# Parallel transformer block: causal attention plus 4-bit gated feed-forward, with residual

A Trainium2 kernel in Tile, and a series of changes to it. Each change is traced through the code, then its result is given.

The kernel normalises 16 token tiles, transposes them into `xnT` and projects queries, keys and values. It then walks causal attention pair of heads by pair: `score_rows` and `maxima` find row maxima for a later pair while `score_cols`, `add_scores`, `exponentials` and `attend` finish the current one, two entries behind through `pending`. Negated maxima are split into three BF16 pieces in `parts`, transposed into `negs` and added to the scores by a matmul. The accumulators `avs`, the projections and some transposes share two one-slot PSUM tags, `m0` and `m1`, and `spare` names the one that the newest `avs` tile does not use. A second phase applies the output projection, decodes 4-bit weights in `piece`, and adds the gated feed-forward into `acc`; tile releases and the code order under `tc.manual_schedule()` order the engines.

## The inputs

The reference program's inputs, by name, type and shape:

~~~text
L0_attn_hidden_states: float32 [1, 2048, 512]
L0_attn_w_qkv: float32 [1536, 512]
L0_attn_w_o: float32 [512, 512]
L0_ffn_gate_W_packed: int32 [4096, 256]
L0_ffn_gate_scales: float32 [4096, 16]
L0_ffn_up_W_packed: int32 [4096, 256]
L0_ffn_up_scales: float32 [4096, 16]
L0_ffn_down_W_packed: int32 [512, 2048]
L0_ffn_down_scales: float32 [512, 128]
~~~

## The kernel

This version passes the check below.

~~~python
import math
from contextlib import ExitStack
import concourse.bass as bass
import concourse.tile as tile
from concourse import mybir
from concourse._compat import with_exitstack
from concourse.masks import make_causal_mask, make_identity
F16 = mybir.dt.float16
BF16 = mybir.dt.bfloat16
F32 = mybir.dt.float32
F32R = mybir.dt.float32r
I32 = mybir.dt.int32
AF = mybir.ActivationFunctionType
ALU = mybir.AluOpType
AX = mybir.AxisListType
PSUM = bass.MemoryType.PSUM
P = 128
S = 2048
H = 512
HEADS = 16
D = H // HEADS
NT = S // P
TB = 512
NTB = S // TB
NK = H // P
NOG = H // P
NP = HEADS // 2
FF = 4096
GN = 512
NG = FF // GN
NC = GN // P
EPS = 1e-5
MASKED = -3.0e38
GELU_A = math.sqrt(0.044715)
GELU_B = 0.7978845608028654
SPLIT = 2.0**-12
HIGH = 0xFFFFF000 - (1 << 32)
HIGH_SCALE = (1.0 + SPLIT) / 4.0
MIXED_SCALE = -0.25 / SPLIT
STEPS = NTB * (NTB + 1) * 2
@with_exitstack
def block_kernel(
    ctx: ExitStack,
    tc: tile.TileContext,
    x: bass.AP,
    w_qk: bass.AP,
    w_v: bass.AP,
    w_o: bass.AP,
    packed: bass.AP,
    scales: bass.AP,
    out: bass.AP,
):
    nc = tc.nc
    const = ctx.enter_context(tc.tile_pool(name="const", bufs=1))
    ident = const.tile([P, P], F32, tag="ident", name="ident")
    make_identity(nc, ident)
    mask_qk = const.tile([P, TB], F32, tag="mask_qk", name="mask_qk")
    nc.vector.memset(mask_qk[:, : TB - P], 0.0)
    make_causal_mask(nc, mask_qk[:, TB - P :], mask_val=MASKED)
    ident_h = const.tile([P, P], BF16, tag="ident_h", name="ident_h")
    nc.vector.tensor_copy(ident_h, ident)
    ones_h = const.tile([P, P], BF16, tag="ones_h", name="ones_h")
    nc.vector.memset(ones_h, 1.0)
    ones = const.tile([P, D], F32, tag="ones", name="ones")
    nc.vector.memset(ones, 1.0)
    late = ctx.enter_context(tc.tile_pool(name="late", bufs=1, side="right"))
    aT = [
        [late.tile([P, TB], F32, tag=f"aT{og}_{b}", name=f"aT{og}_{b}") for b in range(NTB)]
        for og in range(NOG)
    ]
    norm_stack = ExitStack()
    norm = norm_stack.enter_context(tc.tile_pool(name="norm", bufs=1, side="right"))
    xnT = [norm.tile([P, NK, TB], F32, tag=f"xnT{b}", name=f"xnT{b}") for b in range(NTB)]
    with (
        tc.manual_schedule(),
        tc.tile_pool(name="small", bufs=4) as small,
        tc.tile_pool(name="wa", bufs=2) as wa,
        tc.tile_pool(name="vals", bufs=1) as vals,
        tc.tile_pool(name="qk", bufs=9) as qkp,
        tc.tile_pool(name="tops", bufs=6) as topsp,
        tc.tile_pool(name="neg", bufs=8) as negp,
        tc.tile_pool(name="probs", bufs=4) as probs,
        tc.tile_pool(name="sums", bufs=5) as sump,
        tc.tile_pool(name="clip", bufs=2) as clipp,
        tc.tile_pool(name="ps_s", bufs=3, space=PSUM) as ps_s,
        tc.tile_pool(name="ps_t", bufs=3, space=PSUM) as ps_t,
        tc.tile_pool(name="ps_m", bufs=1, space=PSUM) as ps_m,
    ):
        turn = [0]
        def spare(dtype, name):
            i = (turn[0] + 1) % 2
            return ps_m.tile([P, TB], dtype, tag=f"m{i}", name=name)
        v = [vals.tile([P, 4, H], F32, tag=f"v{b}", name=f"v{b}") for b in range(NTB)]
        parts = [vals.tile([P, 4, P], BF16, tag=f"parts{i}", name=f"parts{i}") for i in range(4)]
        for i in range(4):
            nc.gpsimd.memset(parts[i], 0.0)
        def load_qk(og):
            w = wa.tile([P, NK, 2, P], F32, tag="wqk", name=f"wqk{og}")
            nc.sync.dma_start(out=w, in_=w_qk[og].rearrange("p (k a o) -> p k a o", k=NK, a=2))
            return w
        qT, kT = {}, {}
        def project(og, b, which):
            for _ in project_halves(og, b, which):
                pass
        def project_halves(og, b, which):
            w = wqk[og]
            ps = spare(F32, f"ps_qk{og}_{b}_{which}")
            for k in range(NK):
                nc.tensor.matmul(
                    ps,
                    lhsT=w[:, k, which, :],
                    rhs=xnT[b][:, k, :],
                    start=(k == 0),
                    stop=(k == NK - 1),
                )
                if k == 1:
                    yield
            t = qkp.tile([P, TB], F32, tag=f"qk{which}", name=f"qk{which}_{og}_{b}")
            (qT, kT)[which][og, b] = t
            if which == 0:
                nc.scalar.activation(t, ps, AF.Copy, scale=1.0 / math.sqrt(D))
            else:
                nc.scalar.copy(t, ps)
            yield
        units, steps = [], []
        for qb in range(NTB):
            units += [(qb, i, c) for i in range(4) for c in range(qb)]
            units += [(qb, i, qb) for i in reversed(range(4))]
            steps += [(qb, kt) for kt in range(4 * qb + 4)]
        left = {(p, qb): 4 * (qb + 1) for p in range(NP) for qb in range(NTB)}
        tops, negs = {}, {}
        def rows_of(p, h):
            j = 2 * (p % 2) + h
            return slice(D * j, D * (j + 1))
        def tile_of(pool, name):
            return pool.tile([P, TB], F32, tag="s" if pool is ps_s else "t", name=name)
        def score_rows(p, n, pool):
            qb, i, c = units[n]
            w = TB if c < qb else (i + 1) * P
            tiles = []
            for h in range(2):
                rows = rows_of(p, h)
                ps = tile_of(pool, f"ps_s{p}_{n}_{h}")
                nc.tensor.matmul(
                    ps[:, :w],
                    lhsT=qT[p // 2, qb][rows, i * P : (i + 1) * P],
                    rhs=kT[p // 2, c][rows, :w],
                    start=True,
                    stop=True,
                )
                tiles.append(ps)
            return tiles
        def maxima(p, n, tiles):
            qb, i, c = units[n]
            if (p, qb) not in tops:
                tops[p, qb] = topsp.tile([P, 4, 2, NTB], F32, tag="tops", name=f"tops{p}_{qb}")
            w = TB if c < qb else (i + 1) * P
            for h, ps in enumerate(tiles):
                top = tops[p, qb][:, i, h, c : c + 1]
                if c == qb:
                    nc.vector.tensor_tensor_reduce(
                        ps[:, :w], ps[:, :w], mask_qk[:, TB - w :], 1.0, MASKED,
                        ALU.add, ALU.max, top,
                    )
                else:
                    nc.vector.tensor_reduce(top, ps[:, :w], AX.X, ALU.max)
            left[p, qb] -= 1
            if left[p, qb] == 0:
                split(p, qb)
        due, tick = [], [0]
        def split(p, qb):
            negm = negp.tile([P, 4, 2], F32, tag="negm", name=f"negm{p}_{qb}")
            nc.vector.tensor_reduce(
                negm, tops[p, qb][:, :, :, : qb + 1], AX.X, ALU.max, negate=True
            )
            buf = parts[2 * (p % 2) + qb % 2]
            part = buf.rearrange("p i (h w) -> p i h w", h=4)[:, :, 2 * (p % 2) : 2 * (p % 2) + 2]
            for j in range(3):
                nc.gpsimd.tensor_copy(part[:, :, :, j], negm)
                if j < 2:
                    nc.gpsimd.tensor_tensor(negm, negm, part[:, :, :, j], ALU.subtract)
            due.append((tick[0] + 3, p, qb, buf))
        def rows_from_parts():
            _, p, qb, buf = due.pop(0)
            og, half = p // 2, slice(64 * (p % 2), 64 * (p % 2 + 1))
            if p < 2:
                pt = ps_t.tile([P, TB], BF16, tag="t", name=f"pm{p}_{qb}")
            else:
                pt = spare(BF16, f"pm{p}_{qb}")
            for i in range(4):
                nc.tensor.transpose(pt[:, i * P : (i + 1) * P], buf[:, i, :], ident_h)
            if (og, qb) not in negs:
                negs[og, qb] = negp.tile([P, TB], BF16, tag="neg", name=f"neg{og}_{qb}")
            nc.scalar.copy(negs[og, qb][half], pt[half])
        def rows_when_due():
            if due and tick[0] >= due[0][0]:
                rows_from_parts()
            tick[0] += 1
        def score_cols(p, n, pool):
            qb, kt = steps[n]
            c0 = max(0, kt - 4 * qb) * P
            tiles = []
            for h in range(2):
                first = rows_of(p, h).start
                rows = slice(first, first + 3)
                ps = tile_of(pool, f"ps_t{p}_{n}_{h}")
                nc.tensor.matmul(
                    ps[:, c0:],
                    lhsT=ones_h[rows, :],
                    rhs=negs[p // 2, qb][rows, c0:],
                    start=True,
                    stop=False,
                )
                tiles.append(ps)
            return tiles
        def add_scores(p, n, tiles):
            qb, kt = steps[n]
            c0 = max(0, kt - 4 * qb) * P
            for h, ps in enumerate(tiles):
                rows = rows_of(p, h)
                nc.tensor.matmul(
                    ps[:, c0:],
                    lhsT=kT[p // 2, kt // 4][rows, (kt % 4) * P : (kt % 4 + 1) * P],
                    rhs=qT[p // 2, qb][rows, c0:],
                    start=False,
                    stop=True,
                )
        def exponentials(p, n, tiles):
            qb, kt = steps[n]
            c0 = max(0, kt - 4 * qb) * P
            prob = probs.tile([P, 2, TB], F32, tag="prob", name=f"prob{p}_{n}")
            if kt < 4 * qb:
                for h, ps in enumerate(tiles):
                    nc.scalar.activation(prob[:, h, :], ps, AF.Exp)
                return prob
            clip = clipp.tile([P, 2, P], F32, tag="clip", name=f"clip{p}_{n}")
            for h, ps in enumerate(tiles):
                nc.scalar.activation(clip[:, h], ps[:, c0 : c0 + P], AF.Relu, scale=-1.0)
                if c0 + P < TB:
                    nc.scalar.activation(prob[:, h, c0 + P :], ps[:, c0 + P :], AF.Exp)
            diag = prob[:, :, c0 : c0 + P]
            nc.scalar.activation(diag, clip, AF.Exp, scale=-1.0)
            nc.gpsimd.affine_select(
                out=diag,
                in_=diag,
                compare_op=ALU.is_ge,
                fill=0.0,
                base=0,
                pattern=[[0, 2], [1, P]],
                channel_multiplier=-1,
            )
            return prob
        avs, sums = {}, {}
        def attend(p, n, prob):
            qb, kt = steps[n]
            if kt == 0:
                turn[0] = (NTB * p + qb) % 2 if p < NP - 2 else p % 2
                avs[p, qb] = ps_m.tile([P, TB], F32, tag=f"m{turn[0]}", name=f"av{p}_{qb}")
            av = avs[p, qb]
            c0 = max(0, kt - 4 * qb) * P
            for h in range(4):
                head = 2 * p + h % 2
                nc.tensor.matmul(
                    av[D * h : D * (h + 1), c0:],
                    lhsT=v[kt // 4][:, kt % 4, D * head : D * (head + 1)] if h < 2 else ones,
                    rhs=prob[:, h % 2, c0:],
                    start=(kt == 0),
                    stop=(kt == 4 * qb + 3),
                )
            if kt == 4 * qb + 3:
                full.append((p, qb))
        full, invert = [], []
        def keep_attention():
            p, qb = full.pop(0)
            av = avs[p, qb]
            og, half = p // 2, slice(64 * (p % 2), 64 * (p % 2 + 1))
            if p % 2 == 0:
                sums[og, qb] = sump.tile([P, TB], F32, tag="sums", name=f"sums{og}_{qb}")
            nc.scalar.copy(aT[og][qb][half], av[:64])
            nc.vector.tensor_copy(sums[og, qb][half], av[64:])
            if p % 2 == 1:
                invert.extend((og, qb, i) for i in range(4))
        def normalize_attention():
            og, qb, i = invert.pop(0)
            part = sums[og, qb][:, i * P : (i + 1) * P]
            nc.vector.reciprocal(part, part)
            dst = aT[og][qb][:, i * P : (i + 1) * P]
            nc.gpsimd.tensor_tensor(dst, dst, part, ALU.mult)
        wqk = {0: None}
        with (
            tc.tile_pool(name="x", bufs=1) as xp,
            tc.tile_pool(name="xn", bufs=2) as xnp,
        ):
            xs = []
            for t in range(NT):
                xt = xp.tile([P, H], F32, tag=f"x{t % 8}", name=f"x{t}")
                nc.sync.dma_start(out=xt, in_=x[t * P : (t + 1) * P, :])
                xs.append(xt)
                if t == 3:
                    wqk[0] = load_qk(0)
                    wv = xp.tile([P, NK, H], F32, tag="wv", name="wv")
                    nc.sync.dma_start(out=wv, in_=w_v.rearrange("p (k o) -> p k o", k=NK))
            wqk[1] = load_qk(1)
            mvs, rstds = {}, {}
            def statistics(b):
                mv = small.tile([P, 4, 2], F32, tag="mv", name=f"mv{b}")
                for i in range(4):
                    st = small.tile([P, 6], F32, tag="st", name=f"st{b}_{i}")
                    nc.vector.bn_stats(st, xs[4 * b + i])
                    nc.vector.bn_aggr(mv[:, i, :], st)
                ve = small.tile([P, 4], F32, tag="ve", name=f"ve{b}")
                nc.vector.tensor_scalar(ve, mv[:, :, 1], EPS, None, ALU.add)
                sd = small.tile([P, 4], F32, tag="sd", name=f"sd{b}")
                nc.scalar.activation(sd, ve, AF.Sqrt)
                q = small.tile([P, 4], F32, tag="q", name=f"q{b}")
                nc.vector.reciprocal(q, sd)
                nc.vector.tensor_tensor(q, q, ve, ALU.mult)
                nc.vector.tensor_tensor(q, q, sd, ALU.add)
                nc.vector.tensor_scalar(q, q, 0.5, None, ALU.mult)
                rstd = small.tile([P, 4], F32, tag="rstd", name=f"rstd{b}")
                nc.vector.reciprocal(rstd, q)
                mvs[b], rstds[b] = mv, rstd
            xns = {}
            def normalize(b, i):
                xn = xnp.tile([P, NK, 8, 16], F32, tag="xn", name=f"xn{b}_{i}")
                nc.vector.tensor_scalar(
                    xn,
                    xs[4 * b + i].rearrange("p (b r k) -> p k r b", b=16, r=8),
                    mvs[b][:, i, 0:1],
                    rstds[b][:, i : i + 1],
                    ALU.subtract,
                    ALU.mult,
                )
                xns[b, i] = xn
            def flip(b, i):
                pt = ps_m.tile([P, TB], F32, tag=f"m{i % 2 if b == 0 else 0}", name=f"ptx{b}_{i}")
                xn = xns.pop((b, i))
                for k in range(NK):
                    nc.tensor.transpose(
                        pt[:, k * P : (k + 1) * P], xn[:, k].rearrange("p r b -> p (r b)"), ident
                    )
                nc.scalar.copy(
                    xnT[b][:, :, i * P : (i + 1) * P],
                    pt.rearrange("p (k t) -> p k t", k=NK),
                )
            def value_halves(t):
                ps = ps_m.tile([P, H], F32, tag="m0", name=f"ps_v{t}")
                for k in range(NK):
                    nc.tensor.matmul(
                        ps,
                        lhsT=xnT[t // 4][:, k, (t % 4) * P : (t % 4 + 1) * P],
                        rhs=wv[:, k, :],
                        start=(k == 0),
                        stop=(k == NK - 1),
                    )
                    if k == 1:
                        yield
                nc.scalar.copy(v[t // 4][:, t % 4, :], ps)
                yield
            statistics(0)
            for i in range(4):
                normalize(0, i)
                flip(0, i)
            later = [(1, b, which) for b in range(NTB) for which in range(2)]
            n = 0
            for b in range(NTB):
                if b + 1 < NTB:
                    statistics(b + 1)
                    normalize(b + 1, 0)
                project(0, b, 0)
                project(0, b, 1)
                for i in range(4):
                    if b + 1 < NTB:
                        flip(b + 1, i)
                    full_width = [value_halves(4 * b + i)] * 2
                    if b >= 2:
                        full_width += [project_halves(*later.pop(0))] * 2
                    for j in range(b + 1):
                        rows_when_due()
                        tiles = [score_rows(0, n, ps_s), score_rows(1, n, ps_t)]
                        for p in range(2):
                            maxima(p, n, tiles[p])
                        if j == 0 and i < 3 and b + 1 < NTB:
                            normalize(b + 1, i + 1)
                        n += 1
                        for _ in range(-(-len(full_width) // (b + 1 - j))):
                            next(full_width.pop(0))
        pending, waiting = [], False
        for m in range((NP - 2) * STEPS):
            p, n = divmod(m, STEPS)
            ahead = p + 3 if p % 2 == 0 else p + 1
            og, own = p // 2, m % (2 * STEPS)
            rows_when_due()
            ps = score_cols(p, n, ps_t)
            ps_max = score_rows(ahead, n, ps_s)
            add_scores(p, n, ps)
            if len(pending) == 2:
                attend(*pending.pop(0))
            prob = exponentials(p, n, ps)
            maxima(ahead, n, ps_max)
            if waiting:
                keep_attention()
            waiting = bool(full)
            pending.append((p, n, prob))
            qb, kt = steps[n]
            if invert and kt < 4 * qb:
                normalize_attention()
            if og > 0 and og + 1 < NOG and own in (1, 2, 6, 8, 16, 18):
                i = (1, 2, 6, 8, 16, 18).index(own)
                project(og + 1, i // 2 + 1, i % 2)
            if og + 2 < NOG and own in (76, 78):
                project(og + 2, 0, (own - 76) // 2)
            if og + 2 < NOG and own == 20:
                wqk[og + 2] = load_qk(og + 2)
        while due:
            rows_from_parts()
        for n in range(STEPS):
            two = [score_cols(NP - 2, n, ps_t), score_cols(NP - 1, n, ps_s)]
            for i in range(2):
                add_scores(NP - 2 + i, n, two[i])
            for _ in range(2):
                attend(*pending.pop(0))
            for i in range(2):
                pending.append((NP - 2 + i, n, exponentials(NP - 2 + i, n, two[i])))
            while full:
                keep_attention()
            if invert:
                normalize_attention()
        while pending:
            attend(*pending.pop(0))
        while full:
            keep_attention()
        while invert:
            normalize_attention()
    lmp = ctx.enter_context(tc.tile_pool(name="lm", bufs=1, reuse_waits="tile"))
    accp = ctx.enter_context(tc.tile_pool(name="acc", bufs=1, reuse_waits="tile"))
    wdp = ctx.enter_context(tc.tile_pool(name="wd", bufs=2, reuse_waits="tile"))
    stage = ctx.enter_context(tc.tile_pool(name="stage", bufs=3, reuse_waits="tile"))
    tp = ctx.enter_context(tc.tile_pool(name="deq", bufs=2, reuse_waits="tile"))
    gup = ctx.enter_context(tc.tile_pool(name="gu", bufs=4, reuse_waits="tile"))
    ps_f = ctx.enter_context(tc.tile_pool(name="ps_f", bufs=8, space=PSUM))
    def bank(name):
        return ps_f.tile([P, TB], F32, tag="f", name=name)
    W = 2 * P
    def load_words(g, m, j):
        words = packed[g].rearrange("p (m c n) -> p m c n", m=3, c=2)[:, m]
        scale = scales[g].rearrange("b (m n) -> b m n", m=3)[:, m]
        pk = stage.tile([P, W], I32, tag="pk", name=f"pk{g}_{m}_{j}")
        if m < 2:
            cols = slice(j * P, (j + 1) * P)
            nc.sync.dma_start(out=pk.rearrange("p (c n) -> p c n", c=2), in_=words[:, :, cols])
        else:
            cols = slice((j % 2) * W, (j % 2 + 1) * W)
            nc.sync.dma_start(out=pk, in_=words[:, j // 2, cols])
        n = cols.stop - cols.start
        sc = stage.tile([P, W], F32, tag="sc", name=f"sc{g}_{m}_{j}")
        for r in range(8):
            nc.sync.dma_start(out=sc[16 * r : 16 * (r + 1), :n], in_=scale[:, cols])
        return pk, sc
    gu, wd = {}, {}
    def piece(g, m, j, staged):
        key = f"{g}_{m}_{j}"
        pk, sc = staged
        code = tp.tile([P, W], I32, tag="code", name=f"code{key}")
        nc.vector.tensor_scalar(code, pk, 0xFF, None, ALU.bitwise_and)
        yield 0.29
        spread = tp.tile([P, W], I32, tag="spread", name=f"spread{key}")
        nc.vector.scalar_tensor_tensor(
            spread, code, 12, code, ALU.logical_shift_left, ALU.bitwise_or
        )
        yield 0.43
        y = tp.tile([P, W], I32, tag="code", name=f"y{key}")
        nc.vector.tensor_scalar(
            y, spread, 9, 0x0E000E00, ALU.logical_shift_left, ALU.bitwise_and
        )
        yield 0.29
        nc.vector.tensor_scalar(y, y, 0x40004000, None, ALU.bitwise_or)
        yield 0.29
        nc.vector.tensor_scalar(
            spread, spread, 12, 0x80008000 - (1 << 32), ALU.logical_shift_left, ALU.bitwise_and
        )
        yield 0.29
        y16 = y.bitcast(F16)
        mag = tp.tile([P, W], I32, tag="mag", name=f"mag{key}")
        mag16 = mag.bitcast(F16)
        nc.vector.tensor_scalar(mag16, y16, 4.0, -4.0, ALU.min, ALU.add)
        yield 0.29
        nc.vector.tensor_tensor(mag16, mag16, y16, ALU.add)
        yield 0.43
        nc.vector.tensor_tensor(mag, mag, spread, ALU.bitwise_or)
        if m == 2:
            cols = slice((j % 2) * W, (j % 2 + 1) * W)
            for nib in range(2):
                c = 2 * (j // 2) + nib
                if (g, c) not in wd:
                    wd[g, c] = wdp.tile([P, H], F32, tag=f"wd{nib}", name=f"wd{g}_{c}")
                codes = mag16.rearrange("p (n nib) -> p nib n", nib=2)[:, nib]
                nc.gpsimd.tensor_tensor(wd[g, c][:, cols], codes, sc, ALU.mult)
            yield 0.43
            return
        w = tp.tile([P, NK, P], F32, tag="w", name=f"w{key}")
        for c in range(2):
            nc.gpsimd.tensor_tensor(
                w[:, 2 * c : 2 * c + 2],
                mag16.rearrange("p (c n nib) -> p c nib n", c=2, nib=2)[:, c],
                sc[:, :P].unsqueeze(1).to_broadcast([P, 2, P]),
                ALU.mult,
            )
        yield 0.43
        yield None
        parts = gup.tile([P, 3, NK, P], F32R, tag="gu", name=f"gu{key}")
        high = tp.tile([P, NK, P], F32, tag="high", name=f"high{key}")
        nc.vector.tensor_scalar(high.bitcast(I32), w.bitcast(I32), HIGH, None, ALU.bitwise_and)
        nc.gpsimd.tensor_tensor(parts[:, 1], w, high, ALU.subtract)
        nc.scalar.activation(parts[:, 2], high, AF.Copy, scale=SPLIT)
        nc.scalar.copy(parts[:, 0], high)
        nc.gpsimd.tensor_tensor(
            parts[:, 2], parts[:, 2].bitcast(F32), parts[:, 1].bitcast(F32), ALU.subtract
        )
        gu[g, m, j] = parts
        yield 0.43
    pieces = [(0, 0, 0), (0, 1, 0), (0, 2, 0)]
    for g in range(NG):
        for j in range(0, NC, 2):
            pieces += [(g, 0, j + 1), (g, 1, j + 1), (g, 2, j + 1)]
            h, i = (g, j + 2) if j + 2 < NC else (g + 1, 0)
            if h < NG:
                pieces += [(h, 0, i), (h, 1, i), (h, 2, i)]
    staged = []
    def fetch():
        if pieces:
            staged.append((pieces[0], load_words(*pieces.pop(0))))
    def weights():
        rest, made = None, 0
        while True:
            if made < limit[0]:
                key, words = staged.pop(0)
                ops = piece(*key, words)
                for i, cost in enumerate(ops):
                    if cost is None:
                        break
                    yield cost
                    if i == 3 and rest is not None:
                        yield from rest
                        rest = None
                fetch()
                made += 1
                if key[1] < 2:
                    rest = ops
            else:
                if rest is not None:
                    yield from rest
                    rest = None
                yield None
    work = weights()
    budget, limit = [0.0], [3]
    def advance(us):
        budget[0] = min(budget[0] + us, us + 0.3)
        while budget[0] > 0:
            cost = next(work)
            if cost is None:
                return
            budget[0] -= cost
    def need(made):
        while not made():
            assert next(work) is not None
    lm = [lmp.tile([P, 2, NK, TB], F32R, tag=f"lm{b}", name=f"lm{b}") for b in range(NTB)]
    xh = {}
    def end(rest):
        if rest is not None:
            for _ in rest:
                pass
    def token_rest(b, k):
        x, low, mixed = xnT[b][:, k], lm[b][:, 0, k], lm[b][:, 1, k]
        high = tp.tile([P, TB], F32, tag="high", name=f"highx{b}_{k}")
        nc.vector.tensor_scalar(high.bitcast(I32), x.bitcast(I32), HIGH, None, ALU.bitwise_and)
        nc.gpsimd.tensor_tensor(low, x, high, ALU.subtract)
        yield
        nc.vector.scalar_tensor_tensor(
            mixed, high, SPLIT, low.bitcast(F32), ALU.mult, ALU.subtract
        )
        nc.scalar.activation(low, low.bitcast(F32), AF.Copy, scale=1.0 / SPLIT)
    def token_high(b, k):
        xh[b, k] = late.tile([P, TB], F32R, tag=f"aT{k}_{b}", name=f"xh{b}_{k}")
        nc.vector.scalar_tensor_tensor(
            xh[b, k], lm[b][:, 0, k].bitcast(F32), -SPLIT, xnT[b][:, k], ALU.mult, ALU.add
        )
    with tc.manual_schedule():
        wo = []
        for og in range(0, NOG, 2):
            t = gup.tile([P, 3, NK, P], F32, tag="gu", name=f"wo{og}")
            for i in range(2):
                wo.append(t[:, i].rearrange("p k o -> p (k o)"))
                nc.sync.dma_start(out=wo[og + i], in_=w_o[og + i])
        acc = [accp.tile([P, H], F32, tag=f"acc{t}", name=f"acc{t}") for t in range(NT)]
        for t in range(NT):
            nc.sync.dma_start(out=acc[t], in_=x[t * P : (t + 1) * P, :])
            if t in (1, 2, 3):
                fetch()
        tokens = None
        for t in range(NT):
            po = bank(f"po{t}")
            for og in range(NOG):
                nc.tensor.matmul(
                    po,
                    lhsT=aT[og][t // 4][:, (t % 4) * P : (t % 4 + 1) * P],
                    rhs=wo[og],
                    start=(og == 0),
                    stop=(og == NOG - 1),
                )
            nc.vector.tensor_tensor(acc[t], acc[t], po, ALU.add)
            end(tokens)
            tokens = token_rest(t // 4, t % 4)
            next(tokens)
            if t >= 4:
                token_high(t // 4 - 1, t % 4)
            if t >= 3:
                advance(0.9)
        need(lambda: (0, 0, 0) in gu and (0, 1, 0) in gu)
        end(tokens)
        for k in range(NK):
            token_high(NTB - 1, k)
        norm_stack.close()
        ip = ctx.enter_context(
            tc.tile_pool(name="inter", bufs=10, side="right", reuse_waits="tile")
        )
        ep = ctx.enter_context(tc.tile_pool(name="elem", bufs=2, side="right", reuse_waits="tile"))
        def combine(ps, dst, name):
            t = ep.tile([P, TB], F32, tag="t", name=f"t{name}")
            nc.scalar.activation(t, ps[0], AF.Copy, scale=HIGH_SCALE)
            nc.vector.scalar_tensor_tensor(dst, ps[1], MIXED_SCALE, t, ALU.mult, ALU.add)
        def products(g, m, j, b):
            ps = [bank(f"gu{g}_{m}_{j}_{b}_{i}") for i in range(2)]
            parts = gu[g, m, j]
            for k in range(NK):
                for dst, i, mov, start, stop in (
                    (ps[0], 0, xh[b, k], k == 0, False),
                    (ps[0], 1, lm[b][:, 0, k], False, k == NK - 1),
                    (ps[1], 2, lm[b][:, 1, k], k == 0, k == NK - 1),
                ):
                    nc.tensor.matmul(dst, lhsT=parts[:, i, k], rhs=mov, start=start, stop=stop)
            return ps
        inters = {}
        def gate_and_up(g, j, b):
            name = f"{g}_{j}_{b}"
            need(lambda: (g, 0, j) in gu and (g, 1, j) in gu)
            ps = products(g, 0, j, b)
            down()
            gate = ep.tile([P, TB], F32, tag="gate", name=f"gate{name}")
            combine(ps, gate, f"g{name}")
            e = ep.tile([P, TB], F32, tag="e", name=f"e{name}")
            nc.scalar.activation(e, gate, AF.Square, scale=GELU_A)
            advance(0.5)
            nc.vector.scalar_tensor_tensor(e, e, 1.0, gate, ALU.add, ALU.mult)
            nc.scalar.activation(e, e, AF.Tanh, scale=GELU_B)
            add()
            ps = products(g, 1, j, b)
            down()
            nc.vector.scalar_tensor_tensor(gate, e, 1.0, gate, ALU.add, ALU.mult)
            advance(0.8)
            inter = ip.tile([P, TB], F32, tag="inter", name=f"inter{name}")
            combine(ps, inter, f"u{name}")
            nc.vector.scalar_tensor_tensor(inter, gate, 0.5, inter, ALU.mult, ALU.mult)
            inters[g, j, b] = inter
            if j % 2 == 1:
                downs.extend((g, j, 4 * b + i) for i in range(4))
            add()
            advance(1.4)
        downs, adds = [], []
        def down():
            if not downs:
                return
            g, j, t = downs.pop(0)
            po = bank(f"pd{g}_{j}_{t}")
            for c in (j - 1, j):
                nc.tensor.matmul(
                    po,
                    lhsT=inters[g, c, t // 4][:, (t % 4) * P : (t % 4 + 1) * P],
                    rhs=wd[g, c],
                    start=(c == j - 1),
                    stop=(c == j),
                )
            adds.append((g, j, t, po))
        def add():
            if not adds:
                return
            g, j, t, po = adds.pop(0)
            nc.vector.scalar_tensor_tensor(acc[t], po, 0.25, acc[t], ALU.mult, ALU.add)
            if (g, j) == (NG - 1, NC - 1):
                nc.sync.dma_start(out=out[t * P : (t + 1) * P, :], in_=acc[t])
        for g in range(NG):
            for j in range(NC):
                for b in range(NTB):
                    limit[0] = min(3 * (NC * g + j + 2), 3 * NC * NG)
                    gate_and_up(g, j, b)
        while downs:
            down()
            add()
def _arranged(a):
    import numpy as np
    x = np.asarray(a["L0_attn_hidden_states"]).reshape(S, H)
    w = np.asarray(a["L0_attn_w_qkv"])
    w_qk = w[: 2 * H].reshape(2, NOG, P, 16, 8, 4)
    w_qk = w_qk.transpose(1, 4, 3, 5, 0, 2).reshape(NOG, P, NK * 2 * P)
    w_v = w[2 * H :].reshape(H, 16, 8, 4).transpose(2, 1, 3, 0).reshape(P, NK * H)
    w_o = np.asarray(a["L0_attn_w_o"]).T.reshape(NOG, P, H)
    def wide(w):
        w = np.asarray(w).reshape(NG, 16, 8, 4, 16, 8, 2)
        return w.transpose(0, 5, 4, 6, 3, 2, 1).reshape(NG, P, 2 * GN)
    def wide_scales(s):
        return np.asarray(s).reshape(NG, 16, 8, 4, 16).transpose(0, 4, 3, 2, 1).reshape(NG, 16, GN)
    wd = np.asarray(a["L0_ffn_down_W_packed"]).reshape(H, NG, 16, 8, 2)
    wd = wd.transpose(1, 3, 2, 4, 0).reshape(NG, P, 2 * H)
    sd = np.asarray(a["L0_ffn_down_scales"]).reshape(H, NG, 16).transpose(1, 2, 0)
    packed = np.concatenate(
        [wide(a["L0_ffn_gate_W_packed"]), wide(a["L0_ffn_up_W_packed"]), wd], axis=2
    )
    scales = np.concatenate(
        [wide_scales(a["L0_ffn_gate_scales"]), wide_scales(a["L0_ffn_up_scales"]), sd], axis=2
    )
    named = {
        "x": x, "w_qk": w_qk, "w_v": w_v, "w_o": w_o, "packed": packed, "scales": scales
    }
    return {n: np.ascontiguousarray(v) for n, v in named.items()}
def kernel(**inputs):
    import concourse.bacc as bacc
    from concourse.bass_utils import run_bass_kernel_spmd
    arrays = _arranged(inputs)
    nc = bacc.Bacc("TRN2", target_bir_lowering=False, num_devices=1, dynamic_dma_scratch_size=1024)
    args = [
        nc.dram_tensor(n, v.shape, mybir.dt.from_np(v.dtype), kind="ExternalInput").ap()
        for n, v in arrays.items()
    ]
    out = nc.dram_tensor("out", (S, H), F32, kind="ExternalOutput").ap()
    with tile.TileContext(nc) as tc:
        block_kernel(tc, *args, out)
    r = run_bass_kernel_spmd(nc, [arrays], core_ids=[0])
    return r.results[0]["out"].reshape(1, S, H)
~~~

## The check

Each version is built for the chip and then run in the instruction-level simulator with its race detector on. The run must end, and the outputs must be finite and agree with the reference within bounds. A version can fail by a data race (a PSUM bank conflict among them), a semaphore race, a deadlock, NaN or inf, wrong values, a read of memory that it has not written, or a refusal by the build. The simulator fills memory that was never written with NaN and refuses most reads of bytes that still belong to an earlier tile. Tile gives a tile its slot at its first write; tiles of one tag take their slots in the order in which the code first writes them, while other ready work may be reordered; a deadlock over slots is found when the kernel is built.

## Change 1, to the kernel above

~~~diff
--- before.py
+++ after.py
@@ -76,7 +76,7 @@
         tc.tile_pool(name="small", bufs=4) as small,
         tc.tile_pool(name="wa", bufs=2) as wa,
         tc.tile_pool(name="vals", bufs=1) as vals,
-        tc.tile_pool(name="qk", bufs=9) as qkp,
+        tc.tile_pool(name="qk", bufs=10) as qkp,
         tc.tile_pool(name="tops", bufs=6) as topsp,
         tc.tile_pool(name="neg", bufs=8) as negp,
         tc.tile_pool(name="probs", bufs=4) as probs,
@@ -179,7 +179,7 @@
                 nc.gpsimd.tensor_copy(part[:, :, :, j], negm)
                 if j < 2:
                     nc.gpsimd.tensor_tensor(negm, negm, part[:, :, :, j], ALU.subtract)
-            due.append((tick[0] + 3, p, qb, buf))
+            due.append((tick[0] + 4, p, qb, buf))
         def rows_from_parts():
             _, p, qb, buf = due.pop(0)
             og, half = p // 2, slice(64 * (p % 2), 64 * (p % 2 + 1))
~~~

The change gives each tag of the `qk` pool ten slots instead of nine and makes a `due` entry ripen four ticks after its split rather than three. Two things are to be checked: whether the pools open together with `qk` still fit in SBUF, and whether each `parts` buffer is transposed before its next `split` and each `negs` row is written before `score_cols` reads it.

Per partition `const` takes 3,200 bytes, `late` and `norm` 32,768 each, `small` 768, `wa` 8,192, `vals` 36,864, `tops` 768, `neg` 8,448, `probs` 16,384, `sums` 10,240, `clip` 2,048, and `x` with `xn` 28,672. Twenty `qk` slots of 2,048 add 40,960, which makes 222,080. The Trainium skill's SBUF page gives 224 KiB, or 229,376 bytes, and the code sets `dynamic_dma_scratch_size=1024`, so the pools fit.

Splits fall in iterations 3, 11, 23 and 39 of a 40-unit pass, after `tick[0]` was raised. An entry is therefore popped five iterations later, or six where pairs 0 and 1 split together. The tightest reuse of a `parts` buffer is pair 1, block 3, followed by pair 3, block 1, which is 12 iterations.

Block 3 of a pair is written to `negs` in iteration 4 or 5 of the following pass, and `score_cols` first needs it in iteration 24. Blocks 0 to 2 are written before the pair's own pass begins. Pair 6's last entry leaves in `while due:` ahead of the last loop.

Verdict: it passes the check.

Result: the version passed the check.

## Change 2, on top of change 1

~~~diff
--- before.py
+++ after.py
@@ -31,12 +31,11 @@
 NC = GN // P
 EPS = 1e-5
 MASKED = -3.0e38
-GELU_A = math.sqrt(0.044715)
-GELU_B = 0.7978845608028654
 SPLIT = 2.0**-12
 HIGH = 0xFFFFF000 - (1 << 32)
-HIGH_SCALE = (1.0 + SPLIT) / 4.0
-MIXED_SCALE = -0.25 / SPLIT
+TRUE = 2.0**14
+HIGH_SCALE = (1.0 + SPLIT) * TRUE
+MIXED_SCALE = -TRUE / SPLIT
 STEPS = NTB * (NTB + 1) * 2
 @with_exitstack
 def block_kernel(
@@ -302,38 +301,41 @@
                     nc.sync.dma_start(out=wv, in_=w_v.rearrange("p (k o) -> p k o", k=NK))
             wqk[1] = load_qk(1)
             mvs, rstds = {}, {}
-            def statistics(b):
-                mv = small.tile([P, 4, 2], F32, tag="mv", name=f"mv{b}")
-                for i in range(4):
-                    st = small.tile([P, 6], F32, tag="st", name=f"st{b}_{i}")
-                    nc.vector.bn_stats(st, xs[4 * b + i])
+            def statistics(b, first=0, n=4):
+                key = f"{b}_{first}"
+                mv = small.tile([P, n, 2], F32, tag="mv", name=f"mv{key}")
+                for i in range(n):
+                    st = small.tile([P, 6], F32, tag="st", name=f"st{key}_{i}")
+                    nc.vector.bn_stats(st, xs[4 * b + first + i])
                     nc.vector.bn_aggr(mv[:, i, :], st)
-                ve = small.tile([P, 4], F32, tag="ve", name=f"ve{b}")
+                ve = small.tile([P, n], F32, tag="ve", name=f"ve{key}")
                 nc.vector.tensor_scalar(ve, mv[:, :, 1], EPS, None, ALU.add)
-                sd = small.tile([P, 4], F32, tag="sd", name=f"sd{b}")
+                sd = small.tile([P, n], F32, tag="sd", name=f"sd{key}")
                 nc.scalar.activation(sd, ve, AF.Sqrt)
-                q = small.tile([P, 4], F32, tag="q", name=f"q{b}")
+                q = small.tile([P, n], F32, tag="q", name=f"q{key}")
                 nc.vector.reciprocal(q, sd)
                 nc.vector.tensor_tensor(q, q, ve, ALU.mult)
                 nc.vector.tensor_tensor(q, q, sd, ALU.add)
                 nc.vector.tensor_scalar(q, q, 0.5, None, ALU.mult)
-                rstd = small.tile([P, 4], F32, tag="rstd", name=f"rstd{b}")
+                rstd = small.tile([P, n], F32, tag="rstd", name=f"rstd{key}")
                 nc.vector.reciprocal(rstd, q)
-                mvs[b], rstds[b] = mv, rstd
+                for i in range(n):
+                    mvs[b, first + i], rstds[b, first + i] = mv[:, i, 0:1], rstd[:, i : i + 1]
             xns = {}
             def normalize(b, i):
                 xn = xnp.tile([P, NK, 8, 16], F32, tag="xn", name=f"xn{b}_{i}")
                 nc.vector.tensor_scalar(
                     xn,
                     xs[4 * b + i].rearrange("p (b r k) -> p k r b", b=16, r=8),
-                    mvs[b][:, i, 0:1],
-                    rstds[b][:, i : i + 1],
+                    mvs[b, i],
+                    rstds[b, i],
                     ALU.subtract,
                     ALU.mult,
                 )
                 xns[b, i] = xn
             def flip(b, i):
-                pt = ps_m.tile([P, TB], F32, tag=f"m{i % 2 if b == 0 else 0}", name=f"ptx{b}_{i}")
+                bank = i % 2 if b == 0 else b < 3
+                pt = ps_m.tile([P, TB], F32, tag=f"m{int(bank)}", name=f"ptx{b}_{i}")
                 xn = xns.pop((b, i))
                 for k in range(NK):
                     nc.tensor.transpose(
@@ -357,8 +359,9 @@
                         yield
                 nc.scalar.copy(v[t // 4][:, t % 4, :], ps)
                 yield
-            statistics(0)
             for i in range(4):
+                if i % 2 == 0:
+                    statistics(0, i, 2)
                 normalize(0, i)
                 flip(0, i)
             later = [(1, b, which) for b in range(NTB) for which in range(2)]
@@ -474,20 +477,13 @@
             y, spread, 9, 0x0E000E00, ALU.logical_shift_left, ALU.bitwise_and
         )
         yield 0.29
-        nc.vector.tensor_scalar(y, y, 0x40004000, None, ALU.bitwise_or)
-        yield 0.29
         nc.vector.tensor_scalar(
             spread, spread, 12, 0x80008000 - (1 << 32), ALU.logical_shift_left, ALU.bitwise_and
         )
         yield 0.29
-        y16 = y.bitcast(F16)
         mag = tp.tile([P, W], I32, tag="mag", name=f"mag{key}")
         mag16 = mag.bitcast(F16)
-        nc.vector.tensor_scalar(mag16, y16, 4.0, -4.0, ALU.min, ALU.add)
-        yield 0.29
-        nc.vector.tensor_tensor(mag16, mag16, y16, ALU.add)
-        yield 0.43
-        nc.vector.tensor_tensor(mag, mag, spread, ALU.bitwise_or)
+        nc.vector.tensor_tensor(mag, y, spread, ALU.bitwise_or)
         if m == 2:
             cols = slice((j % 2) * W, (j % 2 + 1) * W)
             for nib in range(2):
@@ -648,19 +644,15 @@
             down()
             gate = ep.tile([P, TB], F32, tag="gate", name=f"gate{name}")
             combine(ps, gate, f"g{name}")
-            e = ep.tile([P, TB], F32, tag="e", name=f"e{name}")
-            nc.scalar.activation(e, gate, AF.Square, scale=GELU_A)
+            nc.scalar.activation(gate, gate, AF.Gelu_apprx_tanh)
             advance(0.5)
-            nc.vector.scalar_tensor_tensor(e, e, 1.0, gate, ALU.add, ALU.mult)
-            nc.scalar.activation(e, e, AF.Tanh, scale=GELU_B)
             add()
             ps = products(g, 1, j, b)
             down()
-            nc.vector.scalar_tensor_tensor(gate, e, 1.0, gate, ALU.add, ALU.mult)
             advance(0.8)
             inter = ip.tile([P, TB], F32, tag="inter", name=f"inter{name}")
             combine(ps, inter, f"u{name}")
-            nc.vector.scalar_tensor_tensor(inter, gate, 0.5, inter, ALU.mult, ALU.mult)
+            nc.vector.tensor_tensor(inter, gate, inter, ALU.mult)
             inters[g, j, b] = inter
             if j % 2 == 1:
                 downs.extend((g, j, 4 * b + i) for i in range(4))
@@ -685,7 +677,7 @@
             if not adds:
                 return
             g, j, t, po = adds.pop(0)
-            nc.vector.scalar_tensor_tensor(acc[t], po, 0.25, acc[t], ALU.mult, ALU.add)
+            nc.vector.scalar_tensor_tensor(acc[t], po, TRUE, acc[t], ALU.mult, ALU.add)
             if (g, j) == (NG - 1, NC - 1):
                 nc.sync.dma_start(out=out[t * P : (t + 1) * P, :], in_=acc[t])
         for g in range(NG):
~~~

The change decodes weights as unnormalised F16 bit patterns rescaled by `TRUE`, uses one `Gelu_apprx_tanh` activation, splits the first block's statistics, and moves some `flip` tiles to `m1`. Two things are to be checked: whether `mag16` equals each weight code times the inverse of `TRUE`, undone once in gate, up and down, and whether `flip`, `value_halves` and `project_halves` hand over `m0` and `m1` without overlap.

`y` holds a nibble's low three bits at bits 9 to 11 of each 16-bit half, `spread` its sign at bit 15, and `mag` is their OR. As F16, exponent bits e and mantissa bit m read as 2^(e-15)(1+m/2), or m·2^-15 for e = 0. The code means 2^(e-1)(1+m/2), or m/2, so `mag16` is the code times 2^-14. `w`, `parts` and `wd` carry that factor. `HIGH_SCALE` and `MIXED_SCALE` each contain `TRUE` once for gate and up, and `add` applies it once for down. The half of the tanh form is inside `Gelu_apprx_tanh`, so a plain product is right.

In the block loop `turn[0]` is 0, so `spare` gives `m1`. Blocks 1 and 2 flip on `m1` in rounds 0 and 1, where `full_width` holds no `project_halves`. Block 3 flips on `m0` in round 2. The loop over `j` empties `full_width` before the next `i`, so `value_halves` has issued its copy before that flip. `flip` and `project` issue their copies themselves, and `pm` tiles of pairs 0 and 1 use `ps_t`.

Verdict: it passes the check.

Result: the version passed the check.

## Change 3, on top of change 2

~~~diff
--- before.py
+++ after.py
@@ -36,6 +36,7 @@
 TRUE = 2.0**14
 HIGH_SCALE = (1.0 + SPLIT) * TRUE
 MIXED_SCALE = -TRUE / SPLIT
+ORDER = (1, 2, 3, 0)
 STEPS = NTB * (NTB + 1) * 2
 @with_exitstack
 def block_kernel(
@@ -121,8 +122,9 @@
             else:
                 nc.scalar.copy(t, ps)
             yield
-        units, steps = [], []
-        for qb in range(NTB):
+        units, steps, first = [], [], {}
+        for qb in ORDER:
+            first[qb] = len(units)
             units += [(qb, i, c) for i in range(4) for c in range(qb)]
             units += [(qb, i, qb) for i in reversed(range(4))]
             steps += [(qb, kt) for kt in range(4 * qb + 4)]
@@ -179,10 +181,10 @@
                 if j < 2:
                     nc.gpsimd.tensor_tensor(negm, negm, part[:, :, :, j], ALU.subtract)
             due.append((tick[0] + 4, p, qb, buf))
-        def rows_from_parts():
+        def rows_from_parts(joint):
             _, p, qb, buf = due.pop(0)
             og, half = p // 2, slice(64 * (p % 2), 64 * (p % 2 + 1))
-            if p < 2:
+            if p < 2 or joint:
                 pt = ps_t.tile([P, TB], BF16, tag="t", name=f"pm{p}_{qb}")
             else:
                 pt = spare(BF16, f"pm{p}_{qb}")
@@ -191,9 +193,9 @@
             if (og, qb) not in negs:
                 negs[og, qb] = negp.tile([P, TB], BF16, tag="neg", name=f"neg{og}_{qb}")
             nc.scalar.copy(negs[og, qb][half], pt[half])
-        def rows_when_due():
+        def rows_when_due(joint=False):
             if due and tick[0] >= due[0][0]:
-                rows_from_parts()
+                rows_from_parts(joint)
             tick[0] += 1
         def score_cols(p, n, pool):
             qb, kt = steps[n]
@@ -365,8 +367,8 @@
                 normalize(0, i)
                 flip(0, i)
             later = [(1, b, which) for b in range(NTB) for which in range(2)]
-            n = 0
             for b in range(NTB):
+                n = first[b]
                 if b + 1 < NTB:
                     statistics(b + 1)
                     normalize(b + 1, 0)
@@ -388,6 +390,8 @@
                         n += 1
                         for _ in range(-(-len(full_width) // (b + 1 - j))):
                             next(full_width.pop(0))
+        places = {66: (0, 1), 68: (1, 1), 70: (1, 0)}
+        places_own = {5: (2, 1), 6: (2, 0), 14: (3, 1), 16: (3, 0), 26: (0, 0)}
         pending, waiting = [], False
         for m in range((NP - 2) * STEPS):
             p, n = divmod(m, STEPS)
@@ -408,16 +412,14 @@
             qb, kt = steps[n]
             if invert and kt < 4 * qb:
                 normalize_attention()
-            if og > 0 and og + 1 < NOG and own in (1, 2, 6, 8, 16, 18):
-                i = (1, 2, 6, 8, 16, 18).index(own)
-                project(og + 1, i // 2 + 1, i % 2)
-            if og + 2 < NOG and own in (76, 78):
-                project(og + 2, 0, (own - 76) // 2)
+            if own in places and og + 2 < NOG:
+                project(og + 2, *places[own])
+            if own in places_own and og > 0 and og + 1 < NOG:
+                project(og + 1, *places_own[own])
             if og + 2 < NOG and own == 20:
                 wqk[og + 2] = load_qk(og + 2)
-        while due:
-            rows_from_parts()
         for n in range(STEPS):
+            rows_when_due(joint=True)
             two = [score_cols(NP - 2, n, ps_t), score_cols(NP - 1, n, ps_s)]
             for i in range(2):
                 add_scores(NP - 2 + i, n, two[i])
@@ -589,12 +591,13 @@
                 wo.append(t[:, i].rearrange("p k o -> p (k o)"))
                 nc.sync.dma_start(out=wo[og + i], in_=w_o[og + i])
         acc = [accp.tile([P, H], F32, tag=f"acc{t}", name=f"acc{t}") for t in range(NT)]
-        for t in range(NT):
+        order = [4 * b + i for b in ORDER for i in range(4)]
+        for n, t in enumerate(order):
             nc.sync.dma_start(out=acc[t], in_=x[t * P : (t + 1) * P, :])
-            if t in (1, 2, 3):
+            if n in (1, 2, 3):
                 fetch()
         tokens = None
-        for t in range(NT):
+        for n, t in enumerate(order):
             po = bank(f"po{t}")
             for og in range(NOG):
                 nc.tensor.matmul(
@@ -608,14 +611,14 @@
             end(tokens)
             tokens = token_rest(t // 4, t % 4)
             next(tokens)
-            if t >= 4:
-                token_high(t // 4 - 1, t % 4)
-            if t >= 3:
+            if n >= 4:
+                token_high(ORDER[n // 4 - 1], n % 4)
+            if n >= 3:
                 advance(0.9)
         need(lambda: (0, 0, 0) in gu and (0, 1, 0) in gu)
         end(tokens)
         for k in range(NK):
-            token_high(NTB - 1, k)
+            token_high(ORDER[-1], k)
         norm_stack.close()
         ip = ctx.enter_context(
             tc.tile_pool(name="inter", bufs=10, side="right", reuse_waits="tile")
@@ -682,7 +685,7 @@
                 nc.sync.dma_start(out=out[t * P : (t + 1) * P, :], in_=acc[t])
         for g in range(NG):
             for j in range(NC):
-                for b in range(NTB):
+                for b in ORDER:
                     limit[0] = min(3 * (NC * g + j + 2), 3 * NC * NG)
                     gate_and_up(g, j, b)
         while downs:
~~~

The change processes query blocks in `ORDER`, moves the later projections, and replaces the final drain of `due` with `rows_when_due(joint=True)` in the last loop, taking `pm` from `ps_t`. Two things are to be checked: whether every `qT` and `kT` tile is projected before `score_rows` reads it, and whether the last `pm` gets a slot beside the live `avs` and fills `negs` before `score_cols` reads it.

In a pass, units 0 to 7 belong to block 1, 8 to 19 to block 2, 20 to 35 to block 3 and 36 to 39 to block 0. Steps 66, 68 and 70 make `kT` 0, `kT` 1 and `qT` 1 of `og + 2`, before that group's unit 0. In the next group `kT` 2 and `qT` 2 come at 5 and 6, and are read from units 16 and 8. `kT` 3 and `qT` 3 come at 14 and 16, and are read from 32 and 20. `qT` 0 comes at 26 and is read from 36. At step 68 four, four and two `kT` tiles make ten, the slots of the tag.

Pair 6 splits block 3 in iteration 35 and block 0 in iteration 39 of pass 5, with `tick[0]` at 276 and 280. Their entries ripen at 280 and 284, which are `n` 0 and 4 of the last loop.

`joint=True` sends both to tag `t`, so `m0` and `m1` stay with `avs`. Every earlier `t` tile has its last read issued by the end of the preceding iteration, so a slot comes free. `score_cols` reads these rows only from `n` 20 and 36.

Verdict: it passes the check.

Result: the version passed the check.

## Change 4, on top of change 2

~~~diff
--- before.py
+++ after.py
@@ -359,9 +359,8 @@
                         yield
                 nc.scalar.copy(v[t // 4][:, t % 4, :], ps)
                 yield
+            statistics(0)
             for i in range(4):
-                if i % 2 == 0:
-                    statistics(0, i, 2)
                 normalize(0, i)
                 flip(0, i)
             later = [(1, b, which) for b in range(NTB) for which in range(2)]
@@ -388,6 +387,7 @@
                         n += 1
                         for _ in range(-(-len(full_width) // (b + 1 - j))):
                             next(full_width.pop(0))
+        places = (70, 72, 74, 76, 9, 10, 18, 20)
         pending, waiting = [], False
         for m in range((NP - 2) * STEPS):
             p, n = divmod(m, STEPS)
@@ -408,11 +408,11 @@
             qb, kt = steps[n]
             if invert and kt < 4 * qb:
                 normalize_attention()
-            if og > 0 and og + 1 < NOG and own in (1, 2, 6, 8, 16, 18):
-                i = (1, 2, 6, 8, 16, 18).index(own)
-                project(og + 1, i // 2 + 1, i % 2)
-            if og + 2 < NOG and own in (76, 78):
-                project(og + 2, 0, (own - 76) // 2)
+            if own in places:
+                i = places.index(own)
+                ahead_og = og + 2 if i < 4 else og + 1
+                if (i < 4 or og > 0) and ahead_og < NOG:
+                    project(ahead_og, i // 2, i % 2)
             if og + 2 < NOG and own == 20:
                 wqk[og + 2] = load_qk(og + 2)
         while due:
~~~

The change computes the first block's statistics in one call again and projects the first two blocks of a later head group at steps 70 to 76, the others at steps 9 to 20. Two things are to be checked: whether each `qT` and `kT` tile is written before `score_rows` first reads it, and whether the bank `spare` picks at each new step holds no unfinished or unsaved `avs` tile.

Steps 70 and 72 make `qT` and `kT` of block 0 of `og + 2`, and 74 and 76 those of block 1. Steps 9 and 10 make block 2 of `og + 1`, and 18 and 20 block 3. `score_rows` works on `og + 1`: it reads block 0 at unit 0 and block 1 from unit 4, both made before the group began. It reads `qT` 2 from unit 12, `kT` 2 from 20, `qT` 3 from 24 and `kT` 3 from 36, all after their steps. Group 1 comes from `later`, and `statistics(0)` fills all four `mvs[0, i]` before `normalize(0, 0)`.

In this loop `turn[0]` equals `qb % 2` for the block of the newest `avs` tile. `attend` lags by two, so blocks 0 to 3 open their `avs` tile in iterations 2, 6, 14 and 26 of a pass, and `keep_attention` saves the previous block later in the same iteration.

At 70 to 76, iterations 30 to 36, `spare` gives `m0`, saved in 26. At 9 and 10 it gives `m0`, saved in 6; at 18 and 20, `m1`, saved in 14. No unfinished or unsaved tile is met.

Verdict: it passes the check.

Result: the version passed the check.

## Change 5, to the kernel above

~~~diff
--- before.py
+++ after.py
@@ -385,6 +385,7 @@
                         n += 1
                         for _ in range(-(-len(full_width) // (b + 1 - j))):
                             next(full_width.pop(0))
+        places = (70, 72, 74, 76, 9, 10, 18, 20)
         pending, waiting = [], False
         for m in range((NP - 2) * STEPS):
             p, n = divmod(m, STEPS)
@@ -405,11 +406,11 @@
             qb, kt = steps[n]
             if invert and kt < 4 * qb:
                 normalize_attention()
-            if og > 0 and og + 1 < NOG and own in (1, 2, 6, 8, 16, 18):
-                i = (1, 2, 6, 8, 16, 18).index(own)
-                project(og + 1, i // 2 + 1, i % 2)
-            if og + 2 < NOG and own in (76, 78):
-                project(og + 2, 0, (own - 76) // 2)
+            if own in places:
+                i = places.index(own)
+                ahead_og = og + 2 if i < 4 else og + 1
+                if (i < 4 or og > 0) and ahead_og < NOG:
+                    project(ahead_og, i // 2, i % 2)
             if og + 2 < NOG and own == 20:
                 wqk[og + 2] = load_qk(og + 2)
         while due:
~~~

The change moves the main loop's projections to the steps in `places`, so that four tiles of group `og + 2` are made before the current group ends, with nine `qk` slots per tag. Two things are to be checked: whether the tile whose `qk` slot is reused has had its last read by then, and whether the bank that `spare` returns at those steps is free of a live `avs` tile.

`qk` has nine slots per tag. When group `og` nears its end, four tiles of `og` and four of `og + 1` exist per tag, and steps 70 to 76 add two more, ten in all. In the pair that ends the group, `qT` 0 of `og` is last read in iteration 3, step 43. `kT` 0 is last read by `add_scores` for `kt` 3 of block 3, iteration 27, step 67. The tenth `qT` tile is written at step 74 and the tenth `kT` tile at 76, so in each tag a slot has been released. At steps 9 to 20 all tiles of the group before are finished, and six to eight are in use.

`attend` runs two iterations behind and `keep_attention` one later, so blocks 0, 1 and 2 are saved in iterations 6, 14 and 26, each just after the next block's first matmuls. Steps 70 to 76 are iterations 30 to 36: block 3 is on `m1`, and `m0` was saved in 26. At 9 and 10 `m0` was saved in 6, and at 18 and 20 `m1` was saved in 14. Each returned bank is free.

Verdict: it passes the check.

Result: the version passed the check.

## Change 6, on top of change 2

~~~diff
--- before.py
+++ after.py
@@ -36,6 +36,7 @@
 TRUE = 2.0**14
 HIGH_SCALE = (1.0 + SPLIT) * TRUE
 MIXED_SCALE = -TRUE / SPLIT
+ORDER = (1, 2, 3, 0)
 STEPS = NTB * (NTB + 1) * 2
 @with_exitstack
 def block_kernel(
@@ -121,8 +122,9 @@
             else:
                 nc.scalar.copy(t, ps)
             yield
-        units, steps = [], []
-        for qb in range(NTB):
+        units, steps, first = [], [], {}
+        for qb in ORDER:
+            first[qb] = len(units)
             units += [(qb, i, c) for i in range(4) for c in range(qb)]
             units += [(qb, i, qb) for i in reversed(range(4))]
             steps += [(qb, kt) for kt in range(4 * qb + 4)]
@@ -365,8 +367,8 @@
                 normalize(0, i)
                 flip(0, i)
             later = [(1, b, which) for b in range(NTB) for which in range(2)]
-            n = 0
             for b in range(NTB):
+                n = first[b]
                 if b + 1 < NTB:
                     statistics(b + 1)
                     normalize(b + 1, 0)
@@ -388,6 +390,8 @@
                         n += 1
                         for _ in range(-(-len(full_width) // (b + 1 - j))):
                             next(full_width.pop(0))
+        places = {66: (0, 1), 68: (1, 1), 70: (1, 0)}
+        places_own = {5: (2, 1), 6: (2, 0), 14: (3, 1), 16: (3, 0), 26: (0, 0)}
         pending, waiting = [], False
         for m in range((NP - 2) * STEPS):
             p, n = divmod(m, STEPS)
@@ -408,16 +412,14 @@
             qb, kt = steps[n]
             if invert and kt < 4 * qb:
                 normalize_attention()
-            if og > 0 and og + 1 < NOG and own in (1, 2, 6, 8, 16, 18):
-                i = (1, 2, 6, 8, 16, 18).index(own)
-                project(og + 1, i // 2 + 1, i % 2)
-            if og + 2 < NOG and own in (76, 78):
-                project(og + 2, 0, (own - 76) // 2)
+            if own in places and og + 2 < NOG:
+                project(og + 2, *places[own])
+            if own in places_own and og > 0 and og + 1 < NOG:
+                project(og + 1, *places_own[own])
             if og + 2 < NOG and own == 20:
                 wqk[og + 2] = load_qk(og + 2)
-        while due:
-            rows_from_parts()
         for n in range(STEPS):
+            rows_when_due()
             two = [score_cols(NP - 2, n, ps_t), score_cols(NP - 1, n, ps_s)]
             for i in range(2):
                 add_scores(NP - 2 + i, n, two[i])
@@ -589,12 +591,13 @@
                 wo.append(t[:, i].rearrange("p k o -> p (k o)"))
                 nc.sync.dma_start(out=wo[og + i], in_=w_o[og + i])
         acc = [accp.tile([P, H], F32, tag=f"acc{t}", name=f"acc{t}") for t in range(NT)]
-        for t in range(NT):
+        order = [4 * b + i for b in ORDER for i in range(4)]
+        for n, t in enumerate(order):
             nc.sync.dma_start(out=acc[t], in_=x[t * P : (t + 1) * P, :])
-            if t in (1, 2, 3):
+            if n in (1, 2, 3):
                 fetch()
         tokens = None
-        for t in range(NT):
+        for n, t in enumerate(order):
             po = bank(f"po{t}")
             for og in range(NOG):
                 nc.tensor.matmul(
@@ -608,14 +611,14 @@
             end(tokens)
             tokens = token_rest(t // 4, t % 4)
             next(tokens)
-            if t >= 4:
-                token_high(t // 4 - 1, t % 4)
-            if t >= 3:
+            if n >= 4:
+                token_high(ORDER[n // 4 - 1], n % 4)
+            if n >= 3:
                 advance(0.9)
         need(lambda: (0, 0, 0) in gu and (0, 1, 0) in gu)
         end(tokens)
         for k in range(NK):
-            token_high(NTB - 1, k)
+            token_high(ORDER[-1], k)
         norm_stack.close()
         ip = ctx.enter_context(
             tc.tile_pool(name="inter", bufs=10, side="right", reuse_waits="tile")
@@ -682,7 +685,7 @@
                 nc.sync.dma_start(out=out[t * P : (t + 1) * P, :], in_=acc[t])
         for g in range(NG):
             for j in range(NC):
-                for b in range(NTB):
+                for b in ORDER:
                     limit[0] = min(3 * (NC * g + j + 2), 3 * NC * NG)
                     gate_and_up(g, j, b)
         while downs:
~~~

The change processes query blocks in `ORDER`, reschedules the later projections, and replaces the final drain of `due` with `rows_when_due()` inside the last loop. Two things are to be checked: whether the `ps_m` bank that `spare` gives a `pm` tile in the last loop is not held by an accumulating `avs` tile, and whether each `qT` and `kT` tile is projected before `score_rows` reads it.

Pair 6 finishes block 0 in iteration 39 of pass 5, when `tick[0]` is 280. Its entry ripens at 284, which is `n` 4 of the last loop. At `n` 1 `attend` opens `avs[6, 1]` on `m0` and `avs[7, 1]` on `m1` and leaves `turn[0]` at 1. With `p` 6, `rows_from_parts` calls `spare`, and `(1 + 1) % 2` names `m0`, a tag with one slot.

That slot holds `avs[6, 1]` with three of its eight entries attended. Its last matmuls are `attend(6, 7)`, and its save is `keep_attention`, both in iteration 8. Under `tc.manual_schedule()` they stand behind the transposes, and the Trainium skill's TensorE page says that matmuls start in program order. The transposes wait for `m0`; `m0` waits for `attend(6, 7)`; `attend(6, 7)` waits behind the transposes.

The projections do hold: steps 66 to 70 precede unit 0, and 5, 6, 14, 16 and 26 precede the units 16, 8, 32, 20 and 36 that first read their tiles. The build stops on the closed circle over `m0`.

Verdict: it deadlocks.

Result: the version deadlocked.

~~~text
DeadlockException: Deadlock detected!
Tile pm6_0_6957 (needed by I-6958, InstMatmult from kernel.py::192) is waiting for a slot of tag 'm0' of pool 'ps_m' (bufs=1); all of that tag's slots are held by av6_1_6883.
If the tiles on a line above must be live at the same time, raise bufs= for their tag or give some of them another tag.
  line 730, in kernel: with tile.TileContext(nc) as tc:
~~~

## Change 7, on top of change 2

~~~diff
--- before.py
+++ after.py
@@ -388,6 +388,7 @@
                         n += 1
                         for _ in range(-(-len(full_width) // (b + 1 - j))):
                             next(full_width.pop(0))
+        places = (70, 72, 74, 76, 9, 10, 18, 20)
         pending, waiting = [], False
         for m in range((NP - 2) * STEPS):
             p, n = divmod(m, STEPS)
@@ -408,11 +409,11 @@
             qb, kt = steps[n]
             if invert and kt < 4 * qb:
                 normalize_attention()
-            if og > 0 and og + 1 < NOG and own in (1, 2, 6, 8, 16, 18):
-                i = (1, 2, 6, 8, 16, 18).index(own)
-                project(og + 1, i // 2 + 1, i % 2)
-            if og + 2 < NOG and own in (76, 78):
-                project(og + 2, 0, (own - 76) // 2)
+            if own in places:
+                i = places.index(own)
+                ahead_og = og + 2 if i < 4 else og + 1
+                if (i < 4 or og > 0) and ahead_og < NOG:
+                    project(ahead_og, i // 2, i % 2)
             if og + 2 < NOG and own == 20:
                 wqk[og + 2] = load_qk(og + 2)
         while due:
~~~

The change replaces the main loop's projection steps with the tuple `places`, making blocks 0 and 1 of group `og + 2` at steps 70 to 76 and blocks 2 and 3 of group `og + 1` at steps 9 to 20. Two things are to be checked: whether `spare` returns a `ps_m` bank whose `avs` tile was already copied out, and whether each projection precedes its first `score_rows` read.

`attend` pops an entry two iterations after it was appended, so within a pass the `avs` tiles of blocks 0, 1, 2 and 3 open in iterations 2, 6, 14 and 26, on `m0`, `m1`, `m0` and `m1`. The finished block enters `full` one iteration before each of these, and `waiting` makes `keep_attention` copy it out there, ahead of any `project` of that iteration. Steps 70 to 76 are iterations 30 to 36, where `spare` gives `m0`, copied out in 26. Steps 9 and 10 get `m0`, copied out in 6. Steps 18 and 20 get `m1`, copied out in 14. Every bank returned is therefore saved.

`score_rows` serves group `og + 1` from unit 0 of the group. Blocks 0 and 1 of that group were projected at 70 to 76 of the group before, or by `later` for group 1. `qT` 2 and `kT` 2, from steps 9 and 10, are first read at units 12 and 20. `qT` 3 and `kT` 3, from 18 and 20, are first read at 24 and 36. Each projection precedes its reader.

Verdict: it passes the check.

Result: the version passed the check.
